# A change to a kernel

A Trainium2 kernel in raw Bass. Each change is traced through the code before it is run; then its result is given, and at the end why.

## The inputs

From the reference program:

~~~python
kernel_name = 'mk_flamingo_gated_d2_seqx_r8_cdb7c4'
~~~

The reference program's inputs, by name, type and shape:

~~~text
x: float32 [64, 128, 128]
ctx_1024: float32 [64, 120, 128]
mask_BxS2_if1: int32 [64, 120]
g_xattn: float32 [2]
g_ffn: float32 [2]
L0_xattn_ln_gamma: float32 [128]
L0_xattn_ln_beta: float32 [128]
L0_xattn_W_in: float32 [128, 1024]
L0_xattn_W_out: float32 [1024, 128]
L0_xattn_b_out: float32 [128]
L0_ffn_Wg_s: float32 [256, 128]
L0_ffn_Wu_s: float32 [256, 128]
L0_ffn_Wd_s: float32 [128, 256]
L0_ffn_Wg: float32 [8, 256, 128]
L0_ffn_Wu: float32 [8, 256, 128]
L0_ffn_Wd: float32 [8, 128, 256]
L0_ffn_Wr: float32 [8, 128]
L0_ffn_rb: float32 [8]
L1_xattn_Wq: float32 [128, 1024]
L1_xattn_bq: float32 [1024]
L1_xattn_Wk: float32 [128, 1024]
L1_xattn_bk: float32 [1024]
L1_xattn_Wv: float32 [128, 1024]
L1_xattn_bv: float32 [1024]
L1_xattn_Wo: float32 [1024, 128]
L1_xattn_bo: float32 [128]
L1_ffn_gate_w: float32 [8, 128]
L1_ffn_correction_bias: float32 [8]
L1_ffn_Wg: float32 [8, 128, 64]
L1_ffn_Wu: float32 [8, 128, 64]
L1_ffn_Wd: float32 [8, 64, 128]
L1_ffn_Wg_s: float32 [128, 64]
L1_ffn_Wu_s: float32 [128, 64]
L1_ffn_Wd_s: float32 [64, 128]
~~~

## The kernel

This version passes the check below. Parts that the changes do not touch are left out, as marked.

~~~python
from contextlib import ExitStack
import concourse.bass as bass
from concourse import mybir
F32 = mybir.dt.float32
I32 = mybir.dt.int32
ALU = mybir.AluOpType
ACT = mybir.ActivationFunctionType
AX_X = mybir.AxisListType.X
B, S, D = 64, 128, 128
SC = 120
H, DH = 16, 64
HD = H * DH
MT = HD // 128
NB = 4
G = B // NB
T = NB * S
TC = NB * SC
E = 8
I0 = 256
U0 = E + 1
U1 = E // 2 + 1
# ... lines 22 to 24 left out
NORM2_MIN = 1e-19
MASKED = -1e30
ROUTE_SCALE = 2.5
HB = 4
# ... lines 29 to 41 stand in the diff
    "F0": LN1 | {"xn2": NB, "route": 7, "gate": 1, "craw_in": 16, "mask_in": 16},
# ... lines 43 to 54 stand in the diff
    return sum(RAISED[s].get(sem, 0) for s, _ in stages)
class At:
    def __init__(self, section, index, t):
        self.section, self.index, self.t = section, index, t
    def stage(self):
# ... lines 60 to 65 stand in the diff
        if self.section is LOOP:
            each = raised(LOOP, sem)
            n = raised(FIRST, sem) + raised(LOOP[: self.index], sem) + k
            return self.t * each + n if each else n
        return raised(FIRST, sem) + TRIPS * raised(LOOP, sem) + raised(LAST[: self.index], sem) + k
def run_stages(eng, programs):
    for n, (stage, d) in enumerate(FIRST):
        programs.get(stage, nothing)(d, At(FIRST, n, 0))
    with eng.Fori(0, TRIPS) as t:
        for n, (stage, d) in enumerate(LOOP):
            programs.get(stage, nothing)(t + d, At(LOOP, n, t))
    for n, (stage, d) in enumerate(LAST):
        programs.get(stage, nothing)(TRIPS + d, At(LAST, n, 0))
def nothing(g, at):
    pass
def s_job(n):
# ... lines 82 to 87 stand in the diff
def ot_job(k):
    return 2 + 2 * MT + min(2 * k + AV_LAG - T_LAG + 1, BLK) + k
def u0_job(u, half):
    return half if u == 0 else 2 + 3 * (u - 1) + half
def y0_job(u):
    return 3 * u + 4 if u < U0 - 1 else 3 * u + 2
def u1_job(u):
    return (0, 1)[u] if u < 2 else 3 * u - 3
def y1_job(u, part=0):
    if u == 0:
        return 2
    return (3 * u + 1 if u < U1 - 1 else 3 * u) + part
def flamingo_kernel(nc, x, ctx_in, mask, g_xattn, g_ffn, ln_gamma, ln_beta, w_in, w_out, b_out,
                    w0g, w0u, w0d, w0r, r0b, wq, bq, wk, bk, wv, bv, wo, bo,
                    w1r, c1b, w1g, w1u, w1d, w1gs, w1us, w1ds, out, scratch):
    with ExitStack() as ctx:
        def sb(name, shape, dt=F32):
            return ctx.enter_context(nc.sbuf_tensor(name, shape, dt))
        def sem(name):
            return ctx.enter_context(nc.semaphore(name))
# ... lines 108 to 113 left out
        w0g_sb = sb("w0g_sb", [128, U0, I0])
# ... lines 115 to 119 left out
        w0r_sb = sb("w0r_sb", [128, E])
        w1r_sb = sb("w1r_sb", [128, E])
# ... lines 122 to 132 left out
        ident = sb("ident", [128, 128])
        causal = sb("causal", [128, SC])
        halves = sb("halves", [128, 2])
        before = sb("before", [128, E, E])
# ... lines 137 to 152 left out
        xn = {k: sb(f"xn_{k}", [128, NB, D]) for k in ("L0A", "F0", "L1", "F1")}
        xT = sb("xT", [128, T])
        xTf = sb("xTf", [128, T])
        xT3 = sb("xT3", [128, T])
        cT = sb("cT", [128, NB, SC])
        qT = sb("qT", [128, MT, T])
        kz = sb("kz", [128, NB, MT, 2, SC])
        v_sb = sb("v_sb", [SC, NB, HD])
        qsq = sb("qsq", [128, 2, T])
# ... lines 162 to 180 left out
        vsq = sb("vsq", [SC, HD])
        sg = oT[:].rearrange("p a b q -> p a (b q)")
        lgt = sb("lgt", [128, NB, E])
        gth = sb("gth", [128, NB, E])
        lgt1 = sb("lgt1", [128, NB, E])
        gth1 = sb("gth1", [128, NB, E])
# ... lines 187 to 200 left out
        PA = ctx.enter_context(nc.psum_tensor("PA", [128, A_BANKS, 512], F32))
        PD = ctx.enter_context(nc.psum_tensor("PD", [128, D_BANKS, 512], F32))
        PM = ctx.enter_context(nc.psum_tensor("PM", [128, 512], F32))
        w_attn0 = sem("w_attn0")
        w_small = sem("w_small")
        w_ffn0 = sem("w_ffn0")
        w_attn1 = sem("w_attn1")
        w_ffn1 = sem("w_ffn1")
        const = sem("const")
        gated = sem("gated")
        scaled = sem("scaled")
        bvb = sem("bvb")
        bias1_full = sem("bias1_full")
        a_full, a_done = sem("a_full"), sem("a_done")
        d_full, d_done = sem("d_full"), sem("d_done")
        m_full, m_done = sem("m_full"), sem("m_done")
        x_loaded, c_loaded = sem("x_loaded"), sem("c_loaded")
# ... lines 218 to 224 stand in the diff
        zadd, vs_ready, tanh_ready = sem("zadd"), sem("vs_ready"), sem("tanh_ready")
        res = sem("res")
        mask_ready = sem("mask_ready")
        rmax, exp_ready, rsum, pnorm = sem("rmax"), sem("exp_ready"), sem("rsum"), sem("pnorm")
        route, gate_ready, route1, gate1_ready = sem("route"), sem("gate_ready"), sem("route1"), sem("gate1_ready")
        added = sem("added")
        out_written = sem("out_written")
# ... lines 232 to 235 left out
        SMALL = [(gamma_sb[:], ln_gamma.rearrange("(p a) -> p a", a=1)), (beta_sb[:], ln_beta.rearrange("(p a) -> p a", a=1)),
# ... lines 237 to 242 left out
                 (bq_sb[:], bq), (bk_sb[:], bk), (bv_sb[:], bv), (w0r_sb[:], w0r), (w1r_sb[:], w1r)]
# ... lines 244 to 247 left out
        def _(sp):
            for dst, src in SMALL:
                sp.dma_start(dst, src).then_inc(w_small, 16)
            def s_n(g, at):
                if at.index:
                    sp.wait_ge(res, at("res"))
# ... lines 254 to 259 left out
            def s_l0a(g, at):
# ... lines 261 to 266 left out
                if at.section is FIRST and at.index > 1:
# ... lines 268 to 272 left out
                    sp.dma_start(w1u_sb[:, U1 - 1, 0:64], w1us).then_inc(w_ffn1, 16)
                    for p in range(2):
                        sp.dma_start(w1d_sb[64 * p:64 * p + 64, 0:U1 - 1, p, :], w1d[p]).then_inc(w_ffn1, 16)
                    sp.dma_start(w1d_sb[0:64, U1 - 1, 0, :], w1ds).then_inc(w_ffn1, 16)
            def s_q(g, at):
                sp.wait_ge(d_done, at("d_done", 1))
                sp.dma_start(scratch[g], qrowT[:]).then_inc(scr_written, 16)
                sp.wait_ge(scr_written, at("scr", 16))
                for n in range(RING):
                    load_logs(g, n)
            def s_l0b(g, at):
                for k in range(2 * NB):
                    if k >= 2:
                        sp.wait_ge(d_done, at("d_done", av_job(k - 2) + 1))
                    rows = scratch[g, NB * H + k * 8:NB * H + k * 8 + 8, :].rearrange("(m r) q -> r m q", r=2)
                    for p in range(2):
                        sp.dma_start(ab[64 * p:64 * p + 64, k % 2, :, :],
                                     rows[p].unsqueeze(0).broadcast_to([64, NB, S])).then_inc(ab_loaded[k % 2], 16)
                    for n in (2 * k + RING, 2 * k + RING + 1):
                        if n < BLK:
                            sp.wait_ge(d_done, at("d_done", s_job(n - RING) + 1))
                            load_logs(g, n)
            def s_f0(g, at):
                if at.section is not FIRST:
                    sp.wait_ge(mask_ready, at("mask"))
                    sp.wait_ge(a_done, at("a_done"))
                sp.dma_start(c_raw[:], c_g[g]).then_inc(craw_loaded, 16)
                sp.dma_start(mask_in[:], mask_g[g].rearrange("(a n) -> a n", a=1).broadcast_to([128, TC])).then_inc(mask_loaded, 16)
# ... lines 301 to 307 stand in the diff
        @block.gpsimd
        def _(pool):
            for tile, value in ((ident, 0.0), (causal, 0.0), (halves, 0.0), (before, 1.0), (before4, 1.0),
                                (eps4, LN_EPS), (minus_half, -0.5), (w1d_sb, 0.0), (n2, 1.0)):
                pool.memset(tile[:], value).then_inc(const, 1)
            pool.memset(kz[:], 0.0).then_inc(const, 1)
            pool.wait_ge(const, 10)
            pool.affine_select(out=ident[:], in_=ident[:], compare_op=ALU.not_equal, fill=1.0, base=0,
# ... lines 316 to 323 left out
            pool.affine_select(out=before[:], in_=before[:], compare_op=ALU.is_ge, fill=0.0, base=-1,
# ... lines 325 to 328 left out
            def rstd_of(at, k, n, src, dst, parts=128):
                pool.tensor_tensor(rst[0:parts, dst, :], src, eps4[0:parts, :], ALU.add).then_inc(rstd, 1)
                pool.wait_ge(rstd, at("rstd", k + 1))
                pool.tensor_tensor(rst[0:parts, dst, :], rst[0:parts, dst, :], minus_half[0:parts, :], ALU.pow).then_inc(rstd, 1)
            def p_n(g, at):
# ... lines 334 to 345 left out
            def p_ln(at, slot):
                pool.wait_ge(aggr, at("aggr", NB))
                rstd_of(at, 0, 2, mv[:, (slot - 3) * NB:(slot - 2) * NB, 1], slot)
            def p_l0a(g, at):
# ... lines 350 to 363 stand in the diff
                    pool.wait_ge(zq_loaded[n % RING], at("zq_in", 16 * (n // RING + 1)))
                    blk = er[0:SC, n % RING, :].rearrange("p (h q) -> p h q", h=HB)
                    pool.tensor_tensor(blk, blk, zk[:, n * HB:(n + 1) * HB].unsqueeze(2).broadcast_to([SC, HB, S]),
                                       ALU.add).then_inc(zadd, 1)
                p_ln(at, 5)
            def p_l1(g, at):
                for n in range(BLK):
                    blk = er[:, n % RING, 0:HB * SC].rearrange("p (h k) -> p h k", h=HB)
                    pool.wait_ge(rsum, at("rsum", n + 1))
                    pool.tensor_tensor(blk, blk, rrc[:, n % RING, :].unsqueeze(2).broadcast_to([128, HB, SC]),
# ... lines 374 to 388 stand in the diff
                nc.scalar.activation(cT[:], bank(at, 1)[:, 0:TC].rearrange("p (b k) -> p b k", b=NB), ACT.Identity,
                                     bias=beta_sb[:, 0:1], scale=gamma_sb[:, 0:1]).then_inc(a_done, 1)
                def square(b):
                    act.wait_ge(d_done, at("d_done", 2 * b + 2))
                    if b >= 1:
                        act.wait_ge(kn2_ready, at("kn2", b))
                    nc.scalar.activation(vsq[:], v_sb[:, b, :], ACT.Square).then_inc(vsq_ready, 1)
                for m in range(MT):
                    nc.scalar.activation(qT[:, m, :], bank(at, 2 + m), ACT.Copy).then_inc(a_done, 1)
# ... lines 398 to 408 stand in the diff
                nc.scalar.activation(rn0[:], lg2[:], ACT.Exp, scale=-0.5).then_inc(logs, 1)
            def a_l0b(g, at):
                for n in range(BLK):
                    act.wait_ge(zadd, at("zadd", n + 1))
                    nc.scalar.activation(er[0:SC, n % RING, :], er[0:SC, n % RING, :], ACT.Tanh).then_inc(tanh_ready, 1)
            def a_l1(g, at):
                act.wait_ge(w_small, N_SMALL)
                nc.scalar.activation(xT[:], bank(at, 0), ACT.Copy).then_inc(a_done, 1)
                nc.scalar.activation(cT[:], bank(at, 1)[:, 0:TC].rearrange("p (b k) -> p b k", b=NB),
                                     ACT.Copy).then_inc(a_done, 1)
                for m in range(MT):
                    nc.scalar.activation(qT[:, m, :], bank(at, 2 + 2 * m), ACT.Identity,
                                         bias=bq_sb[:, m:m + 1]).then_inc(a_done, 1)
                    src = bank(at, 3 + 2 * m)[:, 0:TC].rearrange("p (b k) -> p b k", b=NB)
                    nc.scalar.activation(kz[0:64, :, m, 0, :], src[0:64], ACT.Identity, bias=bk_sb[0:64, m:m + 1])
                    nc.scalar.activation(kz[64:128, :, m, 1, :], src[64:128], ACT.Identity,
                                         bias=bk_sb[64:128, m:m + 1]).then_inc(a_done, 1)
                for s in range(BLK + AV_LAG):
                    if 1 <= s <= BLK:
                        n = s - 1
                        act.wait_ge(rmax, at("rmax", 2 * n + 2))
                        for i in range(HB):
                            row = er[:, n % RING, i * SC:(i + 1) * SC]
                            last = nc.scalar.activation(row, row, ACT.Exp, bias=nmx[:, n % RING, i:i + 1], scale=DH ** -0.5,
                                                        accum_out=rsm[:, n % RING, i:i + 1])
                        last.then_inc(exp_ready, 1)
                    if T_LAG <= s < BLK + T_LAG:
                        n = s - T_LAG
                        nc.scalar.activation(pT[:, n % RING, :, :], bank(at, t_job(n))[0:SC, :].rearrange(
                            "p (h q) -> p h q", h=HB), ACT.Copy).then_inc(a_done, 1)
                    if s >= AV_LAG and (s - AV_LAG) % 2 == 0:
                        k = (s - AV_LAG) // 2
                        nc.scalar.activation(oT[:, k % 2, :, :], bank(at, ot_job(k)).rearrange("p (m q) -> p m q", m=NB),
# ... lines 442 to 464 stand in the diff
            dve.wait_ge(gated, 1)
            dve.wait_ge(w_attn0, 32)
            nc.vector.tensor_scalar(wout_sb[:], wout_sb[:], gates[:, 0:1], 0.5, ALU.mult, ALU.mult).then_inc(scaled, 1)
            nc.vector.tensor_scalar(bias0_sb[:], bias0_sb[:], gates[:, 0:1], None, ALU.mult).then_inc(scaled, 1)
            nc.vector.tensor_scalar(bias1_sb[:], bias1_sb[:], gates[:, 1:2], None, ALU.mult).then_inc(scaled, 1)
            def scale_ffn0():
                dve.wait_ge(w_ffn0, 48)
                nc.vector.tensor_scalar(w0d_sb[:], w0d_sb[:], gates[:, 2:3], None, ALU.mult).then_inc(scaled, 1)
            def scale_rest():
                dve.wait_ge(w_attn1, 64)
                nc.vector.tensor_scalar(wo_sb[:], wo_sb[:], gates[:, 1:2], None, ALU.mult).then_inc(scaled, 1)
                for m in range(MT):
                    nc.vector.tensor_copy(oT[:].rearrange("p a b q -> p (a b) q")[:, m, :],
                                          bv_sb[:, m:m + 1].broadcast_to([128, 128])).then_inc(bvb, 1)
                dve.wait_ge(w_ffn1, 16 * 7)
                nc.vector.tensor_scalar(w1d_sb[:], w1d_sb[:], gates[:, 3:4], None, ALU.mult).then_inc(scaled, 1)
                dve.wait_ge(bias1_full, 1)
# ... lines 482 to 488 stand in the diff
                dve.wait_ge(stat, at("stat", k + NB))
                nc.vector.tensor_copy(held[0:parts, :], stats[0:parts, slot, 0:1])
                for b in range(NB):
                    nc.vector.bn_aggr(mv[0:parts, slot + b, :], stats[0:parts, slot + b, :]).then_inc(aggr, 1)
            def normalise(src, dst, slot, r, parts, ready):
                for b in range(NB):
                    nc.vector.tensor_scalar(dst[:, b, :], src[:, b, :], mv[0:parts, slot + b, 0:1],
                                            rst[0:parts, r, b:b + 1], ALU.subtract, ALU.mult).then_inc(ready, 1)
            def v_n(g, at):
                dve.wait_ge(x_loaded, at("x_in", 16))
                row_stats(at, 0, x_in, 0, 128)
                dve.wait_ge(c_loaded, at("c_in", 16))
                row_stats(at, NB, c_in, NB, SC)
                if at.index:
                    finish_norm(at.before(), x1, xn["F0"], 5, xn1_ready)
                dve.wait_ge(rstd, at("rstd", 7))
                normalise(x_in, xn["L0A"], 0, 3, 128, xn0_ready)
                dve.wait_ge(rstd, at("rstd", 9))
                normalise(c_in, c_in, NB, 4, SC, xn0_ready)
            def v_l0a(g, at):
                def key_norms(b):
                    dve.wait_ge(vsq_ready, at("vsq", b + 1))
                    nc.vector.tensor_reduce(nw[0:SC, 1, b * H:(b + 1) * H],
                                            vsq[:].rearrange("p (h d) -> p h d", h=H), AX_X, ALU.add).then_inc(kn2_ready, 1)
                for j in range(2 * NB):
                    b, half = j // 2, j % 2
                    nc.vector.tensor_copy(v_sb[:, b, half * 512:half * 512 + 512], bank(at, j)[0:SC, :]).then_inc(d_done, 1)
                    if j >= 4 and j % 2 == 0:
                        key_norms((j - 4) // 2)
                    if j == 1 and at.before().stage() == "L1":
# ... lines 519 to 521 left out
                dve.wait_ge(kn2_ready, at("kn2", NB))
                nc.vector.tensor_scalar(n2[0:SC, 1, :], nw[0:SC, 1, :], NORM2_MIN, None, ALU.max).then_inc(nrm, 1)
                dve.wait_ge(m_full, at("m_full", 1))
                nc.vector.tensor_scalar(n2[:, 0, :], PM[:, 0:NB * H], NORM2_MIN, None, ALU.max).then_inc(m_done, 1)
                dve.wait_ge(m_done, at("m_done", 1))
                nc.vector.tensor_scalar(nw[:], n2[:], -0.5, None, ALU.mult).then_inc(nrm, 1)
                dve.wait_ge(logs, at("logs", 2))
# ... lines 529 to 546 left out
            def v_l0b(g, at):
# ... lines 548 to 563 left out
            def v_l1(g, at):
                for j in range(2 * NB):
                    b, half = j // 2, j % 2
# ... lines 567 to 618 left out
            def router1(at):
                dve.wait_ge(gate1_ready, at("gate1", 1))
                nc.vector.tensor_scalar(prob1[:], gth1[:], 0.5, 0.5, ALU.mult, ALU.add).then_inc(route1, 1)
# ... lines 622 to 634 left out
            def router1_experts(at):
                ranks(route1, "route1", at, 10, choice, before, E, cmp_a[:], cmp_b[:])
# ... lines 637 to 641 left out
                dve.wait_ge(route1, at("route1", 18))
                nc.vector.reciprocal(wsum[:], wrec[:]).then_inc(route1, 1)
                dve.wait_ge(route1, at("route1", 19))
                nc.vector.tensor_tensor(cw1[:], wsel[:], wsum[:].unsqueeze(2).broadcast_to([128, NB, E]),
                                        ALU.mult).then_inc(route1, 1)
                dve.wait_ge(route1, at("route1", 20))
            def v_f0(g, at):
                if at.section is FIRST:
                    scale_ffn0()
                dve.wait_ge(m_full, at("m_full", 1))
                nc.vector.tensor_tensor(lgt[:], PM[:, 0:NB * E].rearrange("p (b e) -> p b e", b=NB),
                                        r0b_sb[:].unsqueeze(1).broadcast_to([128, NB, E]), ALU.add).then_inc(m_done, 1)
# ... lines 654 to 660 stand in the diff
                        router0(at)
                    if u in (3, 4, 5) and at.before().stage() == "R1":
                        (router1, router1_groups, router1_experts)[u - 3](at.before())
                    if u >= 1:
                        y = bank(at, y0_job(u - 1)).rearrange("p (b d) -> p b d", b=NB)
                        if u == 1:
                            nc.vector.tensor_tensor(x2[:], y, x1[:], ALU.add).then_inc(d_done, 1)
                        else:
                            e = u - 2
                            dve.wait_ge(d_done, at("d_done", y0_job(e) + 1))
# ... lines 671 to 673 left out
                            add.then_inc(d_done, 1)
                dve.wait_ge(d_done, at("d_done", D_JOBS["F0"]))
                row_stats(at, 0, x2, 4 * NB, 128)
                if at.section is LAST:
# ... lines 678 to 690 stand in the diff
                        parts = 64 if u == 0 else 128
                        dve.wait_ge(a_done, at("a_done", 1 + u))
                        nc.vector.tensor_tensor(hid[0:parts, u % 2, 0, :], bank(at, u1_job(u))[0:parts, :],
                                                sg[0:parts, u % 2, :], ALU.mult).then_inc(d_done, 1)
                    if u == 1:
                        if at.before().stage() == "R1":
                            router1(at.before())
                            router1_groups(at.before())
                            router1_experts(at.before())
                        y = bank(at, y1_job(0)).rearrange("p (b d) -> p b d", b=NB)
                        store_taken(g, at)
                        nc.vector.tensor_tensor(y_out[:], y, x3[:], ALU.add).then_inc(d_done, 1)
                    if u >= 2:
                        for part in range(2):
                            dve.wait_ge(d_done, at("d_done", y1_job(u - 2, part if u > 2 else 0) + 1))
                            y = bank(at, y1_job(u - 1, part)).rearrange("p (b e d) -> p b e d", b=2, e=2)
                            for r in range(2):
                                e = 2 * (u - 2) + r
                                for b in range(2):
                                    tile = y_out[:, 2 * part + b, :]
                                    step = nc.vector.scalar_tensor_tensor(tile, y[:, b, r, :], cw1[:, 2 * part + b, e:e + 1],
                                                                          tile, ALU.mult, ALU.add)
                                    last = r == 1 and b == 1
                                    step.then_inc(d_done if last else added, 1)
                                if r == 0:
# ... lines 716 to 738 stand in the diff
                return PM
            def turn_tiles(at, k, src, parts, width):
                dst = a_bank(at, k)
                for b in range(NB):
                    last = pe.transpose(dst[:, b * width:b * width + width], src[:, b, :], ident[0:parts, 0:parts])
                last.then_inc(a_full, 1)
            def head_norms(at, m):
                if m == 0:
                    m_bank(at)
                pe.wait_ge(qsq_ready, at("qsq", m + 1))
# ... lines 749 to 756 stand in the diff
                          start=True, stop=True).then_inc(d_full, 1)
            def t_l0a(g, at):
                if at.section is FIRST and at.index == 1:
                    pe.wait_ge(const, N_CONST)
                    pe.wait_ge(w_attn0, 32)
                pe.wait_ge(xn0_ready, at("xn0", -NB))
                turn_tiles(at, 0, xn["L0A"], 128, S)
                pe.wait_ge(xn0_ready, at("xn0"))
                turn_tiles(at, 1, c_in, SC, SC)
                for m in range(MT):
                    pe.matmul(a_bank(at, 2 + m, 1), win_sb[:, m * 128:(m + 1) * 128], xT[:], start=True, stop=True).then_inc(a_full, 1)
                    pe.wait_ge(a_done, at("a_done", 2))
# ... lines 769 to 788 stand in the diff
                    for m in range(MT):
                        last = pe.matmul(PM[:, 0:D], oT[:].rearrange("p a b q -> p (a b) q")[:, m, :], wo_sb[:, m, :],
                                         start=(m == 0), stop=(m == MT - 1))
                    last.then_inc(bias1_full, 1)
                    pe.wait_ge(scaled, 7)
                    pe.wait_ge(w_small, N_SMALL)
            def attention_out(dst, k):
                b = k // 2
                for i in range(8):
                    h = 8 * (k % 2) + i
                    last = pe.matmul(dst[64 * (i % 2):64 * (i % 2) + 64, (i // 2) * S:(i // 2 + 1) * S],
                                     v_sb[:, b, h * DH:(h + 1) * DH], pT[:, (2 * k + i // 4) % RING, i % 4, :],
                                     start=True, stop=True)
                return last
            def project_out(k, weights):
                b, half = k // 2, k % 2
                for i in range(4):
                    last = pe.matmul(PM[:, b * D:(b + 1) * D], oT[:, k % 2, i, :], weights[:, 4 * half + i, :],
                                     start=(half == 0 and i == 0), stop=(half == 1 and i == 3))
                return last
            def t_l0b(g, at):
                pe.wait_ge(scaled, 3)
                for s in range(BLK + 6):
                    if s < BLK:
                        b = s * HB // H
                        if s == 0:
                            pe.wait_ge(a_done, at("a_done"))
                        dst = d_bank(at, s_job(s))
                        for i in range(HB):
                            h = (s * HB + i) % H
                            last = pe.matmul(dst[0:SC, i * S:(i + 1) * S], kz[:, b, h // 2, h % 2, :],
                                             qT[:, h // 2, b * S:(b + 1) * S], start=True, stop=True)
                        last.then_inc(d_full, 1)
                    if s >= 5 and s % 2 == 1 and (s - 5) // 2 < 2 * NB:
# ... lines 823 to 826 left out
                        last = project_out(k, wout_sb)
                        if k == 2 * NB - 1:
                            last.then_inc(m_full, 1)
                    if s >= 3 and s % 2 == 1 and (s - 3) // 2 < 2 * NB:
                        k = (s - 3) // 2
                        pe.wait_ge(vs_ready, at("vs", 0))
                        dst = d_bank(at, av_job(k), s_job(2 * k + 1) + 1)
                        attention_out(dst, k).then_inc(d_full, 1)
            def t_l1(g, at):
                pe.wait_ge(craw_loaded, at("craw_in"))
                pe.wait_ge(xn2_ready, at("xn2"))
                turn_tiles(at, 0, xn["L1"], 128, S)
# ... lines 839 to 845 left out
                for s in range(BLK + AV_LAG + 2):
                    if s < BLK:
                        b = s * HB // H
                        if s == 0:
                            pe.wait_ge(a_done, at("a_done", 2 + 2 * MT))
                        dst = d_bank(at, 2 * NB + s)
                        for i in range(2):
                            t = (s * HB + 2 * i) % H // 2
                            last = pe.matmul(dst[:, i * 2 * SC:(i + 1) * 2 * SC], qT[:, t, b * S:(b + 1) * S],
                                             kz[:, b, t, :, :].rearrange("p r k -> p (r k)"), start=True, stop=True)
                        last.then_inc(d_full, 1)
                    if T_LAG <= s < BLK + T_LAG:
                        n = s - T_LAG
                        dst = a_bank(at, t_job(n))
                        pe.wait_ge(pnorm, at("pnorm", n + 1))
                        for i in range(HB):
                            last = pe.transpose(dst[0:SC, i * S:(i + 1) * S], er[:, n % RING, i * SC:(i + 1) * SC], ident[:])
                        last.then_inc(a_full, 1)
                    if s >= AV_LAG + 2 and s % 2 == 0 and (s - AV_LAG - 2) // 2 < 2 * NB:
                        k = (s - AV_LAG - 2) // 2
                        if k == 0:
                            m_bank(at)
                        pe.wait_ge(a_done, at("a_done", ot_job(k) + 1))
                        last = project_out(k, wo_sb)
                        if k == 2 * NB - 1:
                            last.then_inc(m_full, 1)
                    if s >= AV_LAG and s % 2 == 0 and (s - AV_LAG) // 2 < 2 * NB:
# ... lines 873 to 897 stand in the diff
                        for b in range(NB):
                            for half in range(2):
                                last = pe.matmul(dst[:, b * D:(b + 1) * D], hid[:, (u - 1) % 2, half, b * S:(b + 1) * S],
                                                 w0d_sb[:, w, half, :], start=(half == 0), stop=(half == 1))
                        last.then_inc(d_full, 1)
# ... lines 903 to 910 stand in the diff
                        w, rows = (U1 - 1, 64) if u == 0 else (u - 1, 128)
                        pe.matmul(a_bank(at, u)[0:rows, :], w1g_sb[:, w, 0:rows], xT3[:], start=True, stop=True).then_inc(a_full, 1)
                        pe.matmul(d_bank(at, u1_job(u))[0:rows, :], w1u_sb[:, w, 0:rows], xT3[:], start=True, stop=True).then_inc(d_full, 1)
                    if u == 1:
                        dst = d_bank(at, y1_job(0), u1_job(0) + 1)
                        for b in range(NB):
                            last = pe.matmul(dst[:, b * D:(b + 1) * D], hid[0:64, 0, 0, b * S:(b + 1) * S],
                                             w1d_sb[0:64, U1 - 1, 0, :], start=True, stop=True)
                        last.then_inc(d_full, 1)
                    if u >= 2:
                        for part in range(2):
                            dst = d_bank(at, y1_job(u - 1, part), u1_job(u - 1) + 1)
                            for i in range(2):
                                b = 2 * part + i
# ... lines 925 to 931 stand in the diff
    from concourse import mybir as _mybir
    from concourse.bass_utils import run_bass_kernel_spmd as _run
    w = {k: _np.asarray(v) for k, v in inputs.items()}
    def rows(a):
        return a.reshape(MT, 128, -1).transpose(1, 0, 2)
# ... lines 937 to 940 left out
    arrays = {
# ... lines 942 to 945 left out
        "w0d": _np.concatenate([w["L0_ffn_Wd"], w["L0_ffn_Wd_s"][None]]).reshape(U0, D, 2, 128).transpose(3, 0, 2, 1),
        "w0r": w["L0_ffn_Wr"].T, "r0b": w["L0_ffn_rb"],
        "wq": w["L1_xattn_Wq"], "bq": w["L1_xattn_bq"].reshape(MT, 128).T,
        "wk": w["L1_xattn_Wk"], "bk": w["L1_xattn_bk"].reshape(MT, 128).T,
# ... lines 950 to 964 left out
~~~

## The check

Each version is built for the chip and then run in the instruction-level simulator with its race detector on. The run must end, and the outputs must be finite and agree with the reference within bounds. A version can fail by a data race, a semaphore race, a deadlock, NaN or inf, wrong values, a read of memory that it has not written, or a refusal by the build. The simulator fills memory that was never written with NaN and refuses most reads of bytes that still belong to an earlier tile.

## Change 1, to the kernel above

~~~diff
--- before.py
+++ after.py
@@ -29,13 +29,16 @@
 BLK = NB * H // HB
 A_BANKS, D_BANKS = 4, 3
 RING = 4
-A_JOBS = {"L0A": 2 + MT + 2 * NB, "L1": 2 + 2 * MT + BLK + 2 * NB, "R1": 1, "F0": 1 + 2 * U0, "F1": U1}
-D_JOBS = {"L0A": 2 * NB, "Q": 1, "L0B": BLK + 2 * NB, "L1": 2 * NB + BLK, "F0": 2 * U0 + U0, "F1": U1 + 2 * (U1 - 1) + 1}
-M_JOBS = {"L0A": 1, "L0B": 1, "L1": 1, "R1": 1, "F0": 1}
+A_JOBS = {"L0A": 2 + MT, "KT": 2 * NB, "L1": 2 + 2 * MT + BLK + 2 * NB, "R1": 1, "F0": 1 + 2 * U0,
+          "F0K": 1 + 2 * U0 + 2 * NB, "F1": U1}
+D_JOBS = {"L0A": 2 * NB, "Q": 1, "L0B": BLK + 2 * NB, "L1": 2 * NB + BLK, "R1": 1, "F0": 2 * U0 + U0,
+          "F0K": 2 * U0 + U0, "F1": U1 + 2 * (U1 - 1) + 1}
+M_JOBS = {"L0A": 1, "L0B": 1, "L1": 1, "F0": 1, "F0K": 1}
 LN1 = {"stat": NB, "aggr": NB, "rstd": 2}
 RAISED = {
     "N": {"stat": 2 * NB, "aggr": 2 * NB, "rstd": 9, "xn0": 2 * NB, "x_in": 16, "c_in": 16},
-    "L0A": {"vsq": NB, "kn2": NB, "qsq": MT, "nrm": 8, "logs": 2, "vs": NB},
+    "L0A": {"vsq": NB, "kn2": NB, "qsq": MT, "qsq_used": MT - 1, "nrm": 8, "logs": 2},
+    "KT": {"vs": NB},
     "Q": {"scr": 16},
     "L0B": LN1 | {"xn1": NB, "zadd": BLK, "tanh": BLK, "res": 1, "zq_in": 16 * BLK // RING, "ab_in": 32 * NB},
     "L1": LN1 | {"xn3": NB, "mask": 2, "rmax": 2 * BLK, "exp": BLK, "rsum": BLK, "pnorm": BLK, "res": 1},
@@ -43,12 +46,13 @@
     "R1": {"gate1": 1, "route1": 20},
     "F1": {"out": 16, "added": 3 * 2 * (U1 - 1)},
 }
+RAISED["F0K"] = RAISED["F0"] | RAISED["KT"]
 for _s in RAISED:
     RAISED[_s] = RAISED[_s] | {"a_full": A_JOBS.get(_s, 0), "a_done": A_JOBS.get(_s, 0),
                                "d_full": D_JOBS.get(_s, 0), "d_done": D_JOBS.get(_s, 0),
                                "m_full": M_JOBS.get(_s, 0), "m_done": M_JOBS.get(_s, 0)}
-FIRST = [("N", 0), ("L0A", 0), ("Q", 0), ("L0B", 0), ("N", 1), ("L0A", 1), ("F0", 0), ("Q", 1)]
-LOOP = [("L0B", 1), ("N", 2), ("L1", 0), ("L0A", 2), ("R1", 0), ("F0", 1), ("Q", 2), ("F1", 0)]
+FIRST = [("N", 0), ("L0A", 0), ("KT", 0), ("Q", 0), ("L0B", 0), ("N", 1), ("L0A", 1), ("F0K", 0), ("Q", 1)]
+LOOP = [("L0B", 1), ("N", 2), ("L1", 0), ("L0A", 2), ("R1", 0), ("F0K", 1), ("Q", 2), ("F1", 0)]
 LAST = [("L0B", 1), ("L1", 0), ("R1", 0), ("F0", 1), ("F1", 0), ("L1", 1), ("R1", 1), ("F1", 1)]
 TRIPS = G - 2
 def raised(stages, sem):
@@ -60,6 +64,12 @@
         return self.section[self.index][0]
     def before(self):
         return At(self.section, self.index - 1, self.t)
+    def latest(self, stage):
+        return At(self.section, max(n for n in range(self.index) if self.section[n][0] == stage), self.t)
+    def bank(self, done, banks, k):
+        return (raised(self.section[:self.index], done) + k) % banks
+    def freed(self, done, banks, k):
+        return max(k - banks + 1, -raised(self.section[:self.index], done))
     def __call__(self, sem, k=0):
         if self.section is FIRST:
             return raised(FIRST[: self.index], sem) + k
@@ -82,6 +92,10 @@
     return n + sum(1 for k in range(2 * NB) if 2 * k + 3 < n)
 def av_job(k):
     return min(2 * k + 4, BLK) + k
+def g0_job(with_kt, u, half=0):
+    return 1 + 2 * u + half + (min(u, 2 * NB) if with_kt else 0)
+def kt_job(j):
+    return 3 * j + 3
 T_LAG, AV_LAG = 4, 6
 def t_job(n):
     return 2 + 2 * MT + n + sum(1 for k in range(2 * NB) if 2 * k + 1 + AV_LAG - 1 < n + T_LAG)
@@ -218,7 +232,8 @@
         craw_loaded, mask_loaded = sem("craw_loaded"), sem("mask_loaded")
         stat, aggr, rstd = sem("stat"), sem("aggr"), sem("rstd")
         xn0_ready, xn1_ready, xn2_ready, xn3_ready = sem("xn0_ready"), sem("xn1_ready"), sem("xn2_ready"), sem("xn3_ready")
-        vsq_ready, kn2_ready, qsq_ready = sem("vsq_ready"), sem("kn2_ready"), sem("qsq_ready")
+        vsq_ready, kn2_ready = sem("vsq_ready"), sem("kn2_ready")
+        qsq_ready, qsq_used = sem("qsq_ready"), sem("qsq_used")
         nrm, logs, scr_written = sem("nrm"), sem("logs"), sem("scr_written")
         zq_loaded = [sem(f"zq_loaded{i}") for i in range(RING)]
         ab_loaded = [sem(f"ab_loaded{i}") for i in range(2)]
@@ -301,7 +316,7 @@
             def s_f1(g, at):
                 sp.wait_ge(d_done, at("d_done", D_JOBS["F1"]))
                 sp.dma_start(out_g[g], y_out[:]).then_inc(out_written, 16)
-            run_stages(sp, {"N": s_n, "L0A": s_l0a, "Q": s_q, "L0B": s_l0b, "F0": s_f0, "F1": s_f1})
+            run_stages(sp, {"N": s_n, "L0A": s_l0a, "Q": s_q, "L0B": s_l0b, "F0": s_f0, "F0K": s_f0, "F1": s_f1})
             sp.wait_ge(out_written, 16 * G)
             sp.wait_ge(scr_written, 16 * G)
         N_CONST = 16
@@ -350,14 +365,17 @@
                 for m in range(MT):
                     pool.wait_ge(a_done, at("a_done", 2 + m + 1))
                     if m >= 2:
-                        pool.wait_ge(a_full, at("a_full", 2 + m + 2))
+                        pool.wait_ge(qsq_used, at("qsq_used", m - 1))
                     pool.tensor_tensor(qsq[:, m % 2, :], qT[:, m, :], qT[:, m, :], ALU.mult).then_inc(qsq_ready, 1)
-                pool.wait_ge(nrm, at("nrm", 7))
-                pool.wait_ge(a_done, at("a_done", A_JOBS["L0A"]))
+            def scale_values(at, job_of):
+                pool.wait_ge(nrm, at("nrm"))
                 for b in range(NB):
+                    pool.wait_ge(a_full, at("a_full", job_of(2 * b + 1) + 1))
                     val = v_sb[:, b, :].rearrange("p (h d) -> p h d", h=H)
                     pool.tensor_tensor(val, val, rkh[:, b * H:(b + 1) * H].unsqueeze(2).broadcast_to([SC, H, DH]),
                                        ALU.mult).then_inc(vs_ready, 1)
+            def p_kt(g, at):
+                scale_values(at, lambda j: j)
             def p_l0b(g, at):
                 pool.wait_ge(nrm, at("nrm"))
                 for n in range(BLK):
@@ -374,15 +392,17 @@
                                        ALU.mult).then_inc(pnorm, 1)
                 p_ln(at, 6)
             def p_f0(g, at):
+                if at.stage() == "F0K":
+                    scale_values(at, kt_job)
                 p_ln(at, 7)
-            run_stages(pool, {"N": p_n, "L0A": p_l0a, "L0B": p_l0b, "L1": p_l1, "F0": p_f0})
+            run_stages(pool, {"N": p_n, "L0A": p_l0a, "KT": p_kt, "L0B": p_l0b, "L1": p_l1, "F0": p_f0, "F0K": p_f0})
         @block.scalar
         def _(act):
             act.wait_ge(w_small, N_SMALL)
             nc.scalar.activation(gates[:], gates_in[:], ACT.Tanh).then_inc(gated, 1)
             def bank(at, k):
                 act.wait_ge(a_full, at("a_full", k + 1))
-                return PA[:, k % A_BANKS, :]
+                return PA[:, at.bank("a_done", A_BANKS, k), :]
             def a_l0a(g, at):
                 nc.scalar.activation(xT[:], bank(at, 0), ACT.Identity, bias=beta_sb[:, 0:1],
                                      scale=gamma_sb[:, 0:1]).then_inc(a_done, 1)
@@ -398,11 +418,16 @@
                     if m >= 3 and m % 2 == 1:
                         square((m - 3) // 2)
                 square(NB - 1)
+            def keys(at, job, j):
+                b, t0 = j // 2, 4 * (j % 2)
+                src = bank(at, job)[:, 0:4 * SC].rearrange("p (t k) -> p t k", t=4)
+                nc.scalar.activation(kz[0:64, b, t0:t0 + 4, 0, :], src[0:64], ACT.Copy)
+                nc.scalar.activation(kz[64:128, b, t0:t0 + 4, 1, :], src[64:128], ACT.Copy).then_inc(a_done, 1)
+            def a_kt(g, at):
+                log_norms(at.latest("L0A"))
                 for j in range(2 * NB):
-                    b, t0 = j // 2, 4 * (j % 2)
-                    src = bank(at, 2 + MT + j)[:, 0:4 * SC].rearrange("p (t k) -> p t k", t=4)
-                    nc.scalar.activation(kz[0:64, b, t0:t0 + 4, 0, :], src[0:64], ACT.Copy)
-                    nc.scalar.activation(kz[64:128, b, t0:t0 + 4, 1, :], src[64:128], ACT.Copy).then_inc(a_done, 1)
+                    keys(at, j, j)
+            def log_norms(at):
                 act.wait_ge(nrm, at("nrm", 2))
                 nc.scalar.activation(lg2[:], n2[:], ACT.Ln).then_inc(logs, 1)
                 act.wait_ge(logs, at("logs", 1))
@@ -442,23 +467,32 @@
                                              ACT.Copy).then_inc(a_done, 1)
             def a_f0(g, at):
                 nc.scalar.activation(xTf[:], bank(at, 0), ACT.Copy).then_inc(a_done, 1)
+                with_kt = at.stage() == "F0K"
+                if with_kt:
+                    log_norms(at.latest("L0A"))
+                if at.before().stage() == "R1":
+                    act.wait_ge(d_done, at.before()("d_done", 1))
+                    nc.scalar.activation(gth1[:], lgt1[:], ACT.Tanh, scale=0.5).then_inc(gate1_ready, 1)
                 act.wait_ge(m_done, at("m_done", 1))
                 nc.scalar.activation(gth[:], lgt[:], ACT.Tanh, scale=0.5).then_inc(gate_ready, 1)
                 for j in range(2 * U0):
                     if j >= 2:
                         act.wait_ge(d_done, at("d_done", u0_job((j - 2) // 2, j % 2) + 1))
-                    nc.scalar.activation(sg[:, j % 2, :], bank(at, 1 + j), ACT.Silu).then_inc(a_done, 1)
+                    nc.scalar.activation(sg[:, j % 2, :], bank(at, g0_job(with_kt, j // 2, j % 2)), ACT.Silu).then_inc(a_done, 1)
+                    if with_kt and j % 2 == 1 and j // 2 < 2 * NB:
+                        keys(at, kt_job(j // 2), j // 2)
             def a_r1(g, at):
                 nc.scalar.activation(xT3[:], bank(at, 0), ACT.Copy).then_inc(a_done, 1)
-                act.wait_ge(m_done, at("m_done", 1))
-                nc.scalar.activation(gth1[:], lgt1[:], ACT.Tanh, scale=0.5).then_inc(gate1_ready, 1)
             def a_f1(g, at):
+                if at.before().stage() == "R1":
+                    act.wait_ge(d_done, at.before()("d_done", 1))
+                    nc.scalar.activation(gth1[:], lgt1[:], ACT.Tanh, scale=0.5).then_inc(gate1_ready, 1)
                 for j in range(U1):
                     if j >= 2:
                         act.wait_ge(d_done, at("d_done", u1_job(j - 2) + 1))
                     parts = 64 if j == 0 else 128
                     nc.scalar.activation(sg[0:parts, j % 2, :], bank(at, j)[0:parts, :], ACT.Silu).then_inc(a_done, 1)
-            run_stages(act, {"L0A": a_l0a, "L0B": a_l0b, "L1": a_l1, "R1": a_r1, "F0": a_f0, "F1": a_f1})
+            run_stages(act, {"L0A": a_l0a, "KT": a_kt, "F0K": a_f0, "L0B": a_l0b, "L1": a_l1, "R1": a_r1, "F0": a_f0, "F1": a_f1})
         @block.vector
         def _(dve):
             dve.wait_ge(const, N_CONST)
@@ -482,7 +516,7 @@
                 nc.vector.tensor_tensor(bias1_sb[:], PM[:, 0:D], bias1_sb[:], ALU.add).then_inc(scaled, 1)
             def bank(at, k):
                 dve.wait_ge(d_full, at("d_full", k + 1))
-                return PD[:, k % D_BANKS, :]
+                return PD[:, at.bank("d_done", D_BANKS, k), :]
             def row_stats(at, k, src, slot, parts):
                 for b in range(NB):
                     nc.vector.bn_stats(stats[0:parts, slot + b, :], src[:, b, :]).then_inc(stat, 1)
@@ -654,7 +688,7 @@
                 for u in range(U0 + 1):
                     if u < U0:
                         for half in range(2):
-                            dve.wait_ge(a_done, at("a_done", 2 + 2 * u + half))
+                            dve.wait_ge(a_done, at("a_done", g0_job(at.stage() == "F0K", u, half) + 1))
                             nc.vector.tensor_tensor(hid[:, u % 2, half, :], bank(at, u0_job(u, half)), sg[:, half, :],
                                                     ALU.mult).then_inc(d_done, 1)
                     if u == 1:
@@ -678,13 +712,12 @@
                     finish_norm(at, x2, xn["L1"], 7, xn2_ready)
             def v_q(g, at):
                 nc.vector.tensor_copy(qrowT[:], bank(at, 0)[:, 0:128]).then_inc(d_done, 1)
-                if at.before().stage() == "F0":
+                if at.before().stage() == "F0K":
                     finish_norm(at.before(), x2, xn["L1"], 7, xn2_ready)
-                if at.section is FIRST and at.index > 2:
+                if at.section is FIRST and at.before().stage() == "F0K":
                     scale_rest()
             def v_r1(g, at):
-                dve.wait_ge(m_full, at("m_full", 1))
-                nc.vector.tensor_copy(lgt1[:], PM[:, 0:NB * E].rearrange("p (b e) -> p b e", b=NB)).then_inc(m_done, 1)
+                nc.vector.tensor_copy(lgt1[:], bank(at, 0)[:, 0:NB * E].rearrange("p (b e) -> p b e", b=NB)).then_inc(d_done, 1)
             def v_f1(g, at):
                 for u in range(U1 + 1):
                     if u < U1:
@@ -716,23 +749,19 @@
                                     dve.wait_ge(added, at("added", 3 * (2 * (u - 2) + part) + 2))
             def store_taken(g, at):
                 dve.wait_ge(out_written, at("out"))
-            run_stages(dve, {"N": v_n, "L0A": v_l0a, "Q": v_q, "L0B": v_l0b, "L1": v_l1, "R1": v_r1, "F0": v_f0, "F1": v_f1})
+            run_stages(dve, {"N": v_n, "L0A": v_l0a, "Q": v_q, "L0B": v_l0b, "L1": v_l1, "R1": v_r1, "F0": v_f0, "F0K": v_f0, "F1": v_f1})
         @block.tensor
         def _(pe):
-            def a_bank(at, k, needs=0):
-                if k == 0:
-                    if not (at.section is FIRST and at.index == 1):
-                        pe.wait_ge(a_done, at("a_done"))
-                elif max(k - A_BANKS + 1, needs) > 0:
-                    pe.wait_ge(a_done, at("a_done", max(k - A_BANKS + 1, needs)))
-                return PA[:, k % A_BANKS, :]
-            def d_bank(at, k, needs=0):
-                if k == 0:
-                    if not (at.section is FIRST and at.index == 1):
-                        pe.wait_ge(d_done, at("d_done"))
-                elif max(k - D_BANKS + 1, needs) > 0:
-                    pe.wait_ge(d_done, at("d_done", max(k - D_BANKS + 1, needs)))
-                return PD[:, k % D_BANKS, :]
+            def a_bank(at, k, needs=-10 ** 6):
+                done = at("a_done", max(at.freed("a_done", A_BANKS, k), needs))
+                if at.section is not FIRST or done > 0:
+                    pe.wait_ge(a_done, done)
+                return PA[:, at.bank("a_done", A_BANKS, k), :]
+            def d_bank(at, k, needs=-10 ** 6):
+                done = at("d_done", max(at.freed("d_done", D_BANKS, k), needs))
+                if at.section is not FIRST or done > 0:
+                    pe.wait_ge(d_done, done)
+                return PD[:, at.bank("d_done", D_BANKS, k), :]
             def m_bank(at):
                 if not (at.section is FIRST and at.index == 1):
                     pe.wait_ge(m_done, at("m_done"))
@@ -749,8 +778,10 @@
                 for b in range(NB):
                     last = pe.matmul(PM[:, b * H + 2 * m:b * H + 2 * m + 2], qsq[:, m % 2, b * S:(b + 1) * S], halves[:],
                                      start=True, stop=True)
-                if m == MT - 1:
-                    last.then_inc(m_full, 1)
+                last.then_inc(m_full if m == MT - 1 else qsq_used, 1)
+            def last_head_norms(at):
+                head_norms(at, MT - 2)
+                head_norms(at, MT - 1)
             def values(at, k, weights):
                 b, half = k // 2, k % 2
                 pe.matmul(d_bank(at, k)[0:SC, :], cT[:, b, :], weights[:, half * 512:half * 512 + 512],
@@ -769,20 +800,23 @@
                     values(at, m, win_sb)
                     if m >= 2:
                         head_norms(at, m - 2)
+            def turn_keys(at, job, j):
+                b, t0 = j // 2, 4 * (j % 2)
+                dst = a_bank(at, job)
+                for i in range(4):
+                    last = pe.transpose(dst[:, i * SC:(i + 1) * SC], v_sb[:, b, (t0 + i) * 128:(t0 + i + 1) * 128],
+                                        ident[0:SC, 0:SC])
+                last.then_inc(a_full, 1)
+            def t_kt(g, at):
+                pe.wait_ge(d_done, at("d_done"))
                 for j in range(2 * NB):
-                    b, t0 = j // 2, 4 * (j % 2)
-                    pe.wait_ge(d_done, at("d_done", 2 * b + 2))
-                    dst = a_bank(at, 2 + MT + j)
-                    for i in range(4):
-                        last = pe.transpose(dst[:, i * SC:(i + 1) * SC], v_sb[:, b, (t0 + i) * 128:(t0 + i + 1) * 128],
-                                            ident[0:SC, 0:SC])
-                    last.then_inc(a_full, 1)
-                    if j < 2:
-                        head_norms(at, MT - 2 + j)
+                    turn_keys(at, j, j)
+                    if j == 1:
+                        last_head_norms(at.latest("L0A"))
             def t_q(g, at):
                 pe.wait_ge(nrm, at("nrm", -2))
                 pe.transpose(d_bank(at, 0)[:, 0:128], qrow[:].rearrange("p a b -> p (a b)"), ident[:]).then_inc(d_full, 1)
-                if at.section is FIRST and at.index > 2:
+                if at.section is FIRST and at.before().stage() == "F0K":
                     pe.wait_ge(scaled, 5)
                     pe.wait_ge(bvb, MT)
                     pe.wait_ge(m_done, at("m_done"))
@@ -873,25 +907,30 @@
                         k = (s - AV_LAG) // 2
                         dst = a_bank(at, ot_job(k), t_job(2 * k + 1) + 1)
                         attention_out(dst, k).then_inc(a_full, 1)
-            def router(at, xT_of, weights):
-                m_bank(at)
+            def router(dst, xT_of, weights):
                 for b in range(NB):
-                    last = pe.matmul(PM[:, b * E:(b + 1) * E], xT_of[:, b * S:(b + 1) * S], weights[:], start=True, stop=True)
-                last.then_inc(m_full, 1)
+                    last = pe.matmul(dst[:, b * E:(b + 1) * E], xT_of[:, b * S:(b + 1) * S], weights[:], start=True, stop=True)
+                return last
             def t_f0(g, at):
                 if at.section is FIRST:
                     pe.wait_ge(scaled, 4)
                 pe.wait_ge(xn1_ready, at("xn1"))
                 turn_tiles(at, 0, xn["F0"], 128, S)
+                with_kt = at.stage() == "F0K"
+                if at.before().stage() == "L0A":
+                    last_head_norms(at.before())
+                m_bank(at)
                 pe.wait_ge(a_done, at("a_done", 1))
-                router(at, xTf, w0r_sb)
+                router(PM, xTf, w0r_sb).then_inc(m_full, 1)
                 for u in range(U0 + 1):
                     if u < U0:
                         w = U0 - 1 if u == 0 else u - 1
                         for half in range(2):
                             cols = slice(half * 128, half * 128 + 128)
-                            pe.matmul(a_bank(at, 1 + 2 * u + half), w0g_sb[:, w, cols], xTf[:], start=True, stop=True).then_inc(a_full, 1)
+                            pe.matmul(a_bank(at, g0_job(with_kt, u, half)), w0g_sb[:, w, cols], xTf[:], start=True, stop=True).then_inc(a_full, 1)
                             pe.matmul(d_bank(at, u0_job(u, half)), w0u_sb[:, w, cols], xTf[:], start=True, stop=True).then_inc(d_full, 1)
+                    if with_kt and u < 2 * NB:
+                        turn_keys(at, kt_job(u), u)
                     if u >= 1:
                         w = U0 - 1 if u == 1 else u - 2
                         dst = d_bank(at, y0_job(u - 1), u0_job(u - 1, 1) + 1)
@@ -903,8 +942,11 @@
             def t_r1(g, at):
                 pe.wait_ge(xn3_ready, at("xn3"))
                 turn_tiles(at, 0, xn["F1"], 128, S)
+                if at.before().stage() == "L0A":
+                    last_head_norms(at.before())
+                dst = d_bank(at, 0)
                 pe.wait_ge(a_done, at("a_done", 1))
-                router(at, xT3, w1r_sb)
+                router(dst, xT3, w1r_sb).then_inc(d_full, 1)
             def t_f1(g, at):
                 for u in range(U1 + 1):
                     if u < U1:
@@ -925,7 +967,7 @@
                                 last = pe.matmul(dst[:, i * 256:(i + 1) * 256], hid[:, (u - 1) % 2, 0, b * S:(b + 1) * S],
                                                  w1d_sb[:, u - 2, :, :].rearrange("p r d -> p (r d)"), start=True, stop=True)
                             last.then_inc(d_full, 1)
-            run_stages(pe, {"L0A": t_l0a, "Q": t_q, "L0B": t_l0b, "L1": t_l1, "R1": t_r1, "F0": t_f0, "F1": t_f1})
+            run_stages(pe, {"L0A": t_l0a, "KT": t_kt, "F0K": t_f0, "Q": t_q, "L0B": t_l0b, "L1": t_l1, "R1": t_r1, "F0": t_f0, "F1": t_f1})
 def kernel(**inputs):
     import numpy as _np
     import concourse.bacc as _bacc
~~~

### Trace

1. Hunks in order.
 - Job tables: L0A loses 2·NB A jobs to a new stage KT. F0K is F0 plus 8 A jobs. R1 moves from PM to one D job. `qsq_used` is added (7 per L0A), and `vs` moves to KT/F0K.
 - FIRST gains KT, and FIRST and LOOP use F0K. LAST keeps F0.
 - `At.latest`, `bank` and `freed` are added: rotation of PA (4) and PD (3) now runs through a whole section.
 - `g0_job` and `kt_job` are added.
 - Pool: qsq reuse waits on `qsq_used`, and the v scaling moves to KT/F0K.
 - ACT: `keys` and `log_norms` move, and `gth1` moves to F0/F0K/F1.
 - DVE: `v_r1` reads PD, and the F0 tests become F0K.
 - PE: `a_bank` and `d_bank` are rewritten, the last two head norms move, and `turn_keys` is interleaved in F0K.

2. Job numbers in F0K. `g0_job`: u=0 gives 1,2; u=1 gives 4,5; u=7 gives 22,23; u=8 gives 25,26. `kt_job`: 3,6,…,24. With job 0 that is 27, equal to 1+18+8. PE issues g,g,kt per u, and ACT runs `sg`,`sg`,`keys` in the same order, so `a_done` counts match job numbers.

3. Bank reuse. With a = jobs earlier in the section + k, the bank is a%4, and `freed` makes the wait section base + max(a-3, 0). Job a-4, the last holder, is then done. For a below 4 the wait is the section base, so every earlier section's job is done, which makes restarting at bank 0 safe whatever FIRST totals. PD works alike with 3: LOOP R1 is job 24+24+8=56, bank 2, waiting for 54, which finishes job 53. In FIRST at L0A index 1, done is 0 for A jobs 0 and 1 and D jobs 0 to 2, and no wait is emitted for them. In LOOP the `or` short-circuits before a comparison on the loop register.

4. The old stage-start wait covered all earlier done counts; the new one is shorter. Does an SBUF access lose its order? L0B's kz and qT keep `pe.wait_ge(a_done, at("a_done"))`. L0A's xT has `needs=1`, and cT has the wait for 2. F1's xT3 is covered by R1's `a_done` 1 on PE. F0's xTf has its own wait.

5. `sg` (an alias of oT) in F1 at j=0,1 has no wait of its own. The last F0K reader is D job u0_job(8,1)=24. PE's y at u=9 uses `needs` = 25, so that read is done before PE issues F1's gate matmul, whose `a_full` ACT awaits. The Trainium skill's TensorE page says MATMULs start and complete in program order, which carries this chain. Entering F0K, ACT's `m_done` wait follows DVE's earlier reads.

6. KT, first trip. PE sends KT jobs 10 and 11, needing `a_done` 7 and 8, both from L0A. After j=1 the last head norms run. ACT begins with `log_norms`, waiting for nrm 2, which needs m_full from those norms; PE reaches them without any KT `a_done`. Job 14 needs 11, the first `keys`, by which time ACT is released. No cycle.

7. F0K after L0A in FIRST. PE turns xn F0, runs the last norms, then `m_bank`. DVE takes PM, raises m_done and nrm 2; ACT does xTf, then the logs. DVE's wait for logs 2 is met after xTf, which needs only the transpose that PE issued before blocking on m_done. In LOOP the norms sit in `t_r1`, after its wait on xn3. Lines 519 to 521, after `if j == 1 and at.before().stage() == "L1"`, are left out; their place puts that work ahead of DVE's m_full wait, but their content is not visible.

8. `qsq_used`: m=0..6 raise 7 in all, equal to MT-1. Pool m=2 needs 1, meaning norm 0 has read slot 0. m=7 needs 6, meaning norm 5 is done; PE issues norm 5 at its own m=7 inside `t_l0a`, so Pool need not wait for R1 or F0K. For the next L0A's m=0, `a_done` comes from a PE job after the old norm 6.

9. v_sb in F0K: `turn_keys` has no wait like `t_kt`'s on d_done. Are DVE's copies ordered before the transpose? `m_bank` waits for L0A's m_done. DVE raised it after `dve.wait_ge(kn2_ready, at("kn2", NB))`; kn2 of b=3 follows vsq 4, and that square waited for d_done 8. The chain of explicit semaphores covers all eight copies.

10. Scaling v in place: Pool waits for all nrm of L0A, hence after the squares and the scale factors, and for `a_full` of job_of(2b+1)+1, so both transposes of batch b have read it. For b=3 in F0K that is kt 24, count 25. L0B's `at("vs", 0)` asks 4 in FIRST, 8+4t in LOOP and 8+4·TRIPS in LAST, matching KT plus F0K. The nrm lines 529 to 546 are left out.

11. F0K steady state: u=1 needs a_done 1,2,3 for jobs 4,5,6; at u=2, a7 needs 4 (`keys` 0 done), and d5 needs 3, DVE's u=1 half 0, which waits for a_done 5. ACT's j=2 waits for d_done 1. All precede it, so it flows. At u=8, a25 needs 22, with `keys` 6 (job 21) the last of them.

12. R1 through PD: 32 columns are written by four start matmuls, and DVE reads the same 32. d_done 1 releases `gth1` in F0, F0K or F1. Router1 at u=3 of F0/F0K, or u=1 of F1, waits for gate1, which ACT raises before any Silu. LAST F1 at index 4 follows F0, so both sides skip. In LOOP, F1 follows Q, likewise. PM in F0K waits for L0A's m_done, correct now that R1 has no M job.

13. Stage tests: Q at FIRST index 8 has F0K before it, so `scale_rest` and PE's bias work run once; index 3 has KT before it. SP, Pool, ACT, DVE and PE all register F0K. DVE has no KT program and needs none. Pool touches only SBUF in the moved code, so its ban on PSUM is respected.

14. Weighing: no printed line leaves an access unordered or a wait without its increment. The riskiest new access is PE's transpose of v_sb in F0K; `m_bank`'s m_done wait with the kn2 chain closes it. The remaining doubt lies in left-out waits that might have relied on old stage positions. The forecast is a pass.

Verdict before the run: it passes the check (chance of passing: 85 in 100).

### Result

The version deadlocked.

~~~text
DeadlockException: Deadlock detected!
simulate(): machine quiescent with 18 timeline(s) still parked — deadlock:
  core 0 I-1144: parked on SemWait { wait: SyncWait { sync_type: semaphore, id: 110, ant_name: Some("a_full"), wait_mode: sem_ge_imm, wait_value: Some(29), wait_reg: None }, receive_overhead_ns: 8 }
  core 0 I-142: parked on SemWait { wait: SyncWait { sync_type: semaphore, id: 113, ant_name: Some("d_done"), wait_mode: sem_ge_imm, wait_value: Some(69), wait_reg: None }, receive_overhead_ns: 0 }
  core 0 I-2581: parked on SemWait { wait: SyncWait { sync_type: semaphore, id: 114, ant_name: Some("m_full"), wait_mode: sem_ge_imm, wait_value: Some(3), wait_reg: None }, receive_overhead_ns: 7 }
[cut]
~~~

## Trying a fix

The printed part of the cut message fits FIRST's second L0A and its F0K: `m_full` 3 is DVE's wait in `v_l0a` (1 for L0A, 1 for L0B, plus 1); `a_full` 29 is ACT's wait for F0K job 0 (10 + 8 + 10, plus 1); `d_done` 69 is SP's in `s_q` (68 plus 1). The change moved the last two head norms into `t_f0`, below `pe.wait_ge(scaled, 4)`. Only `scale_ffn0`, at the head of `v_f0`, raises that fourth count, and DVE cannot leave `v_l0a` before those norms raise `m_full`. DVE also needs `logs` 2, which ACT raises after F0K's tile turn. So the wait must follow both the turn and the norms, yet precede the router and all FFN weights. `t_r1` and `t_kt` print no such `scaled` wait.

~~~diff
--- before.py
+++ after.py
@@ -913,6 +913,4 @@
                 return last
             def t_f0(g, at):
-                if at.section is FIRST:
-                    pe.wait_ge(scaled, 4)
                 pe.wait_ge(xn1_ready, at("xn1"))
                 turn_tiles(at, 0, xn["F0"], 128, S)
@@ -920,4 +918,6 @@
                 if at.before().stage() == "L0A":
                     last_head_norms(at.before())
+                if at.section is FIRST:
+                    pe.wait_ge(scaled, 4)
                 m_bank(at)
                 pe.wait_ge(a_done, at("a_done", 1))
~~~

PE now turns the tiles and raises `m_full` 3 before it waits for `scaled` 4. ACT writes xTf and raises the logs, DVE ends `v_l0a` and enters `v_f0`, where `scale_ffn0` raises the count. The turn and norms read no FFN weight, and the router and gate matmuls stay behind the wait. No count changes. What remains is a second fault that this deadlock hid, in the loop or in left-out lines; a pass is the likelier end. Chance of passing: 84 in 100.

The patched version passed the check.

The run confirms that moving the wait ends the deadlock and that no second fault was behind it in the simulator; the patched version was not run on a chip. The patch cures the fault and gives up no part of the change. "must follow both the turn and the norms, yet precede the router" is too strong at its end: `w0r_sb` is already covered by `pe.wait_ge(scaled, 3)` in `t_l0b`, since those counts follow `gated`, which ACT raises after its wait for `N_SMALL`. So the wait could also stand below the router, ahead of the gate matmuls. The definition of `N_SMALL` is left out, and this takes it to count every load in `SMALL`. The printed part of the deadlock message does not show PE's wait for `scaled` 4; that link is read from the code and borne out by the patched run.

## Why change 1 failed

The rule that decides comes from the code: each engine's program runs in order, so a wait holds back every increment below it, and here each of two engines stood before the increment that the other needed. Before the change, `t_l0a` itself issued the last two head norms and `a_l0a` the logs, so DVE could finish `v_l0a` without anything from `t_f0`. The Trainium skill's page on debugging hangs lists unsatisfiable waits as a cause, so a chip would hang too (not run).

The trace in hindsight. Step 7 went wrong. It began with "PE turns xn F0, runs the last norms, then `m_bank`" and skipped the first lines of `t_f0`, which hold the `scaled` wait. Its "only the transpose that PE issued before blocking on m_done" fails too, since in FIRST that transpose stood behind the same wait.

Both ends were printed: the setup's three `.then_inc(scaled, 1)` and `scale_ffn0()` at the head of `v_f0`, one stage after the `m_full` wait in `v_l0a`. Counting `scaled` to 4 would have shown the cycle.

Step 14's "no printed line leaves an access unordered or a wait without its increment" misses that an increment can exist but lie behind the wait it must release. Step 6's no-cycle result concerns KT and stands. Step 11's flow starts after the `scaled` wait, so it did not test it. The bank and job counts of steps 2 and 3 recheck, and the patched version keeps them.

To carry over. When an increment is moved into a later stage of one engine's program, list every wait that now precedes it there, and check that the engine raising each one is not itself parked, directly or through another engine, on the moved increment, first-pass-only waits included.
